# A change to a kernel

A Trainium2 kernel in raw Bass. Each change is traced through the code before it is run; then its result is given, and at the end why.

## The inputs

From the reference program:

~~~python
kernel_name = 'mk_macaron_d4_jaxref_r8_9ecdd6'
~~~

The reference program's inputs, by name, type and shape:

~~~text
L0_attn_x: float32 [4, 512, 128]
L0_attn_wq: float32 [128, 128]
L0_attn_bq: float32 [128]
L0_attn_wu: float32 [128, 128]
L0_attn_bu: float32 [128]
L0_ffn_router_w: float32 [128, 8]
L0_ffn_w0_kernel: float32 [8, 128, 688]
L0_ffn_w1_kernel: float32 [8, 128, 688]
L0_ffn_wo_kernel: float32 [8, 688, 128]
L1_attn_attention_mask: int32 [4, 512]
L1_attn_Wk: float32 [128, 128]
L1_attn_bk: float32 [128]
L1_attn_Wka: float32 [128, 128]
L1_attn_bka: float32 [128]
L1_attn_Wv: float32 [128, 128]
L1_attn_bv: float32 [128]
L1_attn_gamma: float32 [128]
L1_attn_beta: float32 [128]
L1_ffn_w1_w: float32 [512, 128]
L1_ffn_w1_s: float32 [512]
L1_ffn_w2_w: float32 [512, 128]
L1_ffn_w2_s: float32 [512]
L1_ffn_h1_w: float32 [512, 512]
L1_ffn_h1_s: float32 [512]
L1_ffn_h2_w: float32 [512, 512]
L1_ffn_h2_s: float32 [512]
L1_ffn_w3_w: float32 [128, 512]
L1_ffn_w3_s: float32 [128]
L2_attn_Wq: float32 [128, 128]
L2_attn_bq: float32 [128]
L2_attn_Wk: float32 [128, 128]
L2_attn_bk: float32 [128]
L2_attn_Wv: float32 [128, 128]
L2_attn_bv: float32 [128]
L2_attn_Wo: float32 [128, 128]
L2_attn_bo: float32 [128]
L2_ffn_Wr: float32 [128, 8]
L2_ffn_br: float32 [8]
L2_ffn_W_up: float32 [4, 128, 341]
L2_ffn_b_up: float32 [4, 341]
L2_ffn_W_down: float32 [8, 341, 128]
L2_ffn_b_down: float32 [8, 128]
L3_attn_w_q: float32 [128, 128]
L3_attn_w_k: float32 [128, 128]
L3_attn_w_v: float32 [128, 128]
L3_attn_w_o: float32 [128, 128]
L3_ffn_Wr: float32 [128, 8]
L3_ffn_br: float32 [8]
L3_ffn_W1: float32 [8, 128, 512]
L3_ffn_b1: float32 [8, 512]
L3_ffn_W2: float32 [8, 512, 256]
L3_ffn_b2: float32 [8, 256]
L3_ffn_W3: float32 [8, 256, 128]
L3_ffn_b3: float32 [8, 128]
~~~

## The kernel

This version passes the check below. Parts that the changes do not touch are left out, as marked.

~~~python
from contextlib import ExitStack
import numpy as np
import concourse.bass as bass
from concourse import mybir
ALU = mybir.AluOpType
ACT = mybir.ActivationFunctionType
F32 = mybir.dt.float32
BF16 = mybir.dt.bfloat16
F32R = mybir.dt.float32r
I32 = mybir.dt.int32
U32 = mybir.dt.uint32
X = mybir.AxisListType.X
EPS = 1e-5
NT = 16
CHUNKS = 4
FH = 688
L0T = [(i * 128, min(128, FH - i * 128)) for i in range(6)]
FM = 341
L2T = [(0, 128), (128, 128), (256, 85)]
LAST = 12
class Signal:
    def __init__(self, sem):
        self.sem, self.n, self.value, self.counted = sem, 0, {}, False
    def tick(self, *key):
        self.n += 1
        self.value[key] = self.n
        return self.sem, 1
    def land(self, *key):
        self.n += 16
        self.value[key] = self.n
        return self.sem, 16
    def at(self, *key):
        return self.sem, self.value[key] if self.counted else 1
    def now(self):
        return self.sem, self.n
class Queue:
    def __init__(self, e, counting=False):
        self.e, self.passed, self.counting = e, {}, counting
    def wait_ge(self, sem, value):
        if value and self.passed.get(sem.name, 0) < value:
            self.passed[sem.name] = value
            self.e.wait_ge(sem, value)
class Counting:
    def __getattr__(self, name):
        return lambda *a, **k: self
class Stage:
    def __init__(self, pe, act, dve, pool, sp, banks=None, free=None):
# ... lines 48 to 58 stand in the diff
def mm3(e, o, l, r, start=True, stop=True):
    e.matmul(o, l[0], r[0], start=start, stop=False)
    e.matmul(o, l[0], r[1], start=False, stop=False)
    return e.matmul(o, l[1], r[0], start=False, stop=stop)
def build(nc, ins, out):
    ctx = ExitStack()
    with ctx:
        signals = []
        def signal(name):
            signals.append(Signal(ctx.enter_context(nc.semaphore(name))))
            return signals[-1]
        sb = lambda n, s, d=F32: ctx.enter_context(nc.sbuf_tensor(n, s, d))
        wide = [ctx.enter_context(nc.psum_tensor(f"bank{i}", [128, 1024], F32))[:, :] for i in range(4)]
        bank = [wide[i // 2][:, i % 2 * 512:i % 2 * 512 + 512] for i in range(8)]
# ... lines 73 to 76 left out
        XN, XNr = zip(*[pair(f"xn{i}", [128, NT, 128]) for i in range(2)])
        XT, XTr = zip(*[pair(f"xT{i}", [128, 2048]) for i in range(2)])
# ... lines 79 to 84 left out
        mem = {"n": 0, "used": [], "tensors": {}}
        def take(name, n, dt=F32):
            size = -(-n * (2 if dt == BF16 else 4) // 64) * 64
# ... lines 88 to 95 left out
        def twin(name, n):
            a = take(name, n)
            mem["n"] += 1
            return a, nc.alloc_sbuf_tensor_at(f"{name}l{mem['n']}", [128, n], F32R, offset=mem["used"][-1][0])[:, :]
        def fine(name, n):
            return take(name + "h", n, F32R), take(name + "l", n, F32R)
        def part(pair, *at):
            return [z[at] for z in pair]
        def cF(name):
            a, b = CF_AT[name]
            return cf[:, a:b]
# ... lines 107 to 110 left out
        identb, tri, onesb = cB("ident"), cB("tri"), cB("ones")
        te3 = lambda z: z.rearrange("p (t e) -> p t e", e=8)
# ... lines 113 to 117 left out
        pre_in = [signal("pre_in0"), signal("pre_in1")]
        step, steppool = signal("dve_step"), signal("pool_step")
# ... lines 120 to 122 left out
        feat, xt_set, route_mm, logits = (signal(n) for n in ("feat", "xt_set", "route_mm", "logits"))
        exp_set = signal("exp_set")
        w_hi, w_set, w_lo, x_hi, x_set, x_lo = (signal(n) for n in ("w_hi", "w_set", "w_lo", "x_hi", "x_set", "x_lo"))
        mask_set, rank, slot_set, one_hot, dispatched = (signal(n) for n in ("mask_set", "rank", "slot_set", "one_hot", "dispatched"))
        up_done, gelu_set, down_done, y_done = (signal(n) for n in ("up_done", "gelu_set", "down_done", "y_done"))
        def transpose(e, o, i):
            p = i.shape[0]
            return e.transpose(o, i, ident[0:p, 0:p] if i.dtype == F32 else identb[0:p, 0:p])
# ... lines 131 to 175 left out
        def finish_pe(q, m, c, stage, pre):
            if m < LAST:
                if c == 3:
                    pre.pe(q)
                if m != 4 and c >= 2:
                    features_pe(q, m, c - 2, stage)
        def finish_act(q, m, c, stage, pre):
            if m < LAST:
                if c == 3:
                    pre.act(q)
                if m != 4 and c >= 2:
                    features_act(q, m, c - 2, stage)
                    pre.halve_act(q, c - 2)
        def finish_dve(q, m, c, pre, ready=None):
            if m < LAST:
                if c == 3:
                    pre.dve(q)
                if c > 0:
                    norm_dve(q, m, c - 1)
                q.wait_ge(*(ready or xsum.at(m, c)))
                stats_dve(q, m, c, x, var)
# ... lines 197 to 285 left out
            def halve_act(q, c):
                q.wait_ge(*xn_set.at(m, c))
                q.e.copy(part(hi, c), part(xn, c)).then_inc(*x_hi.tick(m, c))
            def halve_pool(q, c):
                q.wait_ge(*x_hi.at(m, c))
                q.e.tensor_tensor(part(lo, c), part(xn, c), part(hi, c).bitcast(F32), ALU.subtract).then_inc(*x_lo.tick(m, c))
            return Pre(sp, (hi, lo), route=rw, halve_act=halve_act, halve_pool=halve_pool)
        def l0_ffn(n, pre, prepare):
# ... lines 294 to 476 left out
                def up(i, f):
                    fn = L0T[f][1]
                    if 6 * i + f >= 4:
                        q.wait_ge(*hid_set.at(n, *divmod(6 * i + f - 4, 6)))
                    q.wait_ge(*up_done.at(n, i, f))
                    e.activation(qr[(6 * i + f) % 4][0:fn, :], up_bank(i, f)[0][0:fn, :], ACT.Gelu_apprx_tanh, bias=0.0,
                                 scale=1.0).then_inc(*gelu_set.tick(n, i, f))
                def down(i):
                    if i >= 4:
                        q.wait_ge(*turned.at(n, "eo", i // 2 - 2, 1))
                    q.wait_ge(*down_done.at(n, i))
                    e.copy(eoT[i // 2 % 2].rearrange("p (g s c) -> p g s c", g=8, s=2)[:, :, i % 2, :],
                           bank[6].rearrange("p (g c) -> p g c", g=8)).then_inc(*eo_set.tick(n, i))
# ... lines 490 to 527 left out
                def chain(a):
                    a.then_inc(*step.tick())
                    q.wait_ge(*step.now())
# ... lines 531 to 571 left out
                def low(i, f):
                    fn, r = L0T[f][1], ring(i, f)
                    q.wait_ge(*hid_hi.at(n, i, f))
                    e.tensor_tensor(hid[1][r][0:fn, :], qr[(6 * i + f) % 4][0:fn, :], hid[0][r][0:fn, :].bitcast(F32),
                                    ALU.subtract).then_inc(*hid_set.tick(n, i, f))
# ... lines 577 to 630 left out
            def pool(q):
                e = q.e
                def split_in(i, k):
                    w, low = w_in[i % 3][k]
                    q.wait_ge(*w_hi.at(n, i, k))
                    e.tensor_tensor(low, w, wh[i % 2][k].bitcast(F32), ALU.subtract).then_inc(*w_lo.tick(n, i, k))
                def split_out(i):
                    w, low = w_out[i % 2]
# ... lines 639 to 642 left out
                def high(i, f):
                    fn = L0T[f][1]
# ... lines 645 to 666 left out
            def sp(q):
                e = q.e
                def load_in(i):
# ... lines 670 to 673 left out
                    w0, w1 = (ins[f"L0_ffn_w{k}_kernel"][i] for k in range(2))
# ... lines 675 to 677 left out
                def load_out(i):
                    if i >= 2:
                        q.wait_ge(*down_done.at(n, i - 2))
# ... lines 681 to 691 left out
                q.wait_ge(*down_done.at(n, 7))
# ... lines 693 to 695 left out
                nxt.late(q)
            def free(q, what):
                if what == "logits":
                    q.wait_ge(*gates_set.at(n, 3, 1))
                else:
                    q.wait_ge(*(mul_set.at(n, 7, 5) if what < 2 else xt_set.at(m, what - 2)))
            stage = Stage(pe, act, dve, pool, sp, {0: 4, 1: 5, 2: 4, 3: 5, "logits": 6}, free)
            return stage, nxt
# ... lines 704 to 714 stand in the diff
                for s in ("w1", "w2"):
                    e.dma_start(raw[s], ins[s + "T"]).then_inc(*pre_in[m % 2].land(m))
                for s in ("h1", "h2"):
                    e.dma_start(v4(raw[s]), ins[s + "T"].rearrange("(k p) n -> p k n", p=128)).then_inc(*pre_in[m % 2].land(m))
                for i, s in enumerate(("w1_s", "w2_s", "h1_s", "h2_s")):
                    e.dma_start(sc[:, i, :], ins[s]).then_inc(*pre_in[m % 2].land(m))
                e.dma_start(v4(w3), ins["w3T"].rearrange("(k p) n -> p k n", p=128)).then_inc(*pre_in[m % 2].land(m))
                e.dma_start(s3, ins["L1_ffn_w3_s"].partition_broadcast(128)).then_inc(*pre_in[m % 2].land(m))
            def act(q):
                q.wait_ge(*pre_in[m % 2].at(m))
                for s in raw:
                    q.e.copy(W[s][0], raw[s]).then_inc(*w_hi.tick(m, s))
            def dve(q):
                q.wait_ge(*pre_in[m % 2].at(m))
# ... lines 729 to 748 stand in the diff
            uses = []
            for s, c in steps:
                uses += [(k, c, f) for f in range(4) for k in (("a", "b") if s == "up" else (s,))]
            place, before = turns(uses, 6)
            quick = [(s, c, f) for s, c in steps if s in ("up", "h1") for f in range(4)]
            q_at, q_before = turns(quick, 3)
            refills = [(s, c) for s, c in steps if s in ("up", "h1")]
            h_at, h_before = turns(refills, 3)
            wcol = lambda s, o: part(W[s], slice(None), slice(o, o + 128))
            hcol = lambda i, k: part(hr[i], slice(None), slice(k * 512, (k + 1) * 512))
            gone = {"a": gelu_set, "b": l1_q, "h1": gelu_set, "h2": gelu_set, "down": step}
            def pe(q):
                e = q.e
                def claim(use):
                    if before[use]:
                        q.wait_ge(*gone[before[use][0]].at(n, *before[use]))
                    return bank[place[use]]
                def up(c):
                    q.wait_ge(*w_set.at(n, "w2"))
                    q.wait_ge(*x_set.at(n, c))
                    for f in range(4):
                        p = claim(("a", c, f))
                        mm3(e, p, wcol("w1", f * 128), xx[c % 2]).then_inc(*up_done.tick(n, c, f))
                        p = claim(("b", c, f))
                        mm3(e, p, wcol("w2", f * 128), xx[c % 2]).then_inc(*l1_b.tick(n, c, f))
# ... lines 774 to 782 left out
                def down(c):
# ... lines 784 to 797 left out
            def act(q):
# ... lines 799 to 803 left out
                def claim(s, c, f):
                    b = q_before[s, c, f]
                    if b:
                        q.wait_ge(*(l1_h if b[0] == "up" else l1_g).at(n, *b[1:]))
                    return tr[q_at[s, c, f]]
# ... lines 809 to 823 left out
                def h1(c):
# ... lines 825 to 831 left out
                def h2(c):
# ... lines 833 to 848 left out
            def dve(q):
# ... lines 850 to 856 left out
                def up(c):
                    for f in range(4):
# ... lines 859 to 861 left out
                        e.scalar_tensor_tensor(t, bank[place["b", c, f]], sc[:, 1, f:f + 1], t, ALU.mult, ALU.mult).then_inc(*l1_q.tick(n, "b", c, f))
# ... lines 863 to 867 left out
                def h1(c):
# ... lines 869 to 871 left out
                def down(c):
                    for j in range(4):
# ... lines 874 to 876 left out
                        e.scalar_tensor_tensor(y, bank[place["down", c, j]][:, 0:128], 0.5, s3, ALU.mult, ALU.mult).then_inc(*step.tick(n, "down", c, j))
                        q.wait_ge(*step.now())
                        e.tensor_tensor(x[:, t, :], x[:, t, :], y, ALU.add).then_inc(*xsum.tick(*tile_key(m, t)))
                    finish_dve(q, m, c, nxt)
                q.wait_ge(*pre_in[n % 2].at(n))
                halve_x(0)
                for s, c in steps:
                    if s == "up":
                        up(c)
                    elif s == "h1":
                        h1(c)
# ... lines 888 to 897 stand in the diff
                nxt.late(q)
            def free(q, what):
                if what == "logits":
                    q.wait_ge(*xsum.at(m, 3))
                elif what >= 2:
                    q.wait_ge(*xt_set.at(m, what - 2))
# ... lines 904 to 907 left out
        def pre_l1_attn(m):
            wk, wka, wv, cols = take("wk", 128), take("wka", 128), take("wv", 128), take("cols", 5)
            vals, kw, kk = (take(s, 2048) for s in ("vals", "kw", "kk"))
            keys = [take("keys", 512) for _ in range(2)]
            xn, xT = XN[m % 2], XT[m % 2]
# ... lines 913 to 923 left out
            def claim(q, use):
                b = before[use]
                if b:
                    q.wait_ge(*{"x": w4_xt, "k": key_set, "v": key_set, "w": key_set, "o": xsum}[b[0]].at(
                        *((m + 1, b[1]) if b[0] == "o" else b)))
                return bank[place[use]]
# ... lines 930 to 970 left out
            def act(q):
                project_act(q, 0)
            def dve(q):
                q.wait_ge(*pre_in[m % 2].at(m))
                q.e.tensor_scalar(cols[:, 3:4], cols[:, 3:4], 128 ** -0.5, None, ALU.mult).then_inc(*step.tick("bias"))
                turn_dve(q, 0)
# ... lines 977 to 980 left out
        def l1_attn(n, pre, prepare):
            m = n + 1
            xn = XN[n % 2]
            cols, vals, kw, kk, place, claim, turn_pe, turn_dve, project_pe, project_act, project_pool = pre.buf
            cum, pr = take("cum", 2048), take("pr", 2048)
            nxt = prepare(m)
            ones = cF("onesrow")
# ... lines 988 to 1002 left out
            def act(q):
                for c in range(CHUNKS):
                    if c + 1 < CHUNKS:
                        project_act(q, c + 1)
                    if c > 0:
                        finish_act(q, m, c - 1, stage, nxt)
                finish_act(q, m, CHUNKS - 1, stage, nxt)
# ... lines 1010 to 1038 left out
            def pool(q):
                for c in range(CHUNKS):
                    if c + 1 < CHUNKS:
                        project_pool(q, c + 1)
                    if c > 0:
                        finish_pool(q, m, c - 1, nxt)
                finish_pool(q, m, CHUNKS - 1, nxt)
            def sp(q):
                nxt.sp(q)
                for c in range(CHUNKS):
                    finish_sp(q, m, c)
                nxt.late(q)
            def free(q, what):
                if what != "logits" and what >= 2:
# ... lines 1053 to 1239 stand in the diff
                    a.then_inc(*step.tick())
                    q.wait_ge(*step.now())
                q.wait_ge(*logits.at(n))
                q.wait_ge(*pre_in[n % 2].at(n))
                lg = te3(lg_sb[:, :])
                chain(e.tensor_tensor(tmp, lg, wrb.unsqueeze(1).to_broadcast([128, NT, 8]), ALU.add))
                router_dve(q, n, tmp, raw, tmp, mx)
                chain(e.memset(sel[0][:, 3, :], 0.0))
                r4 = raw.unsqueeze(1).to_broadcast([128, 3, NT, 8])
                for s, bit in enumerate(bits):
                    now, lo = sel[s % 2], sel[s % 2][:, 3, :]
                    for j in range(3):
                        a = e.tensor_scalar(cand[:, j, :].bitcast(I32), lo.bitcast(I32), (j + 1) << bit, None, ALU.bitwise_or)
                    chain(a)
                    e.tensor_tensor(cmpb.rearrange("p (j t e) -> p j t e", j=3, e=8), r4, cand.unsqueeze(2).to_broadcast([128, 3, NT, 8]),
                                    ALU.is_ge).then_inc(*found.tick(n, s))
                    q.wait_ge(*counted.at(n, s))
                    chain(e.tensor_reduce(cnt.rearrange("p (j e) -> p j e", e=8),
                                          bank[3][:, 0:384].rearrange("p (j t e) -> p j e t", j=3, e=8), X, ALU.add))
# ... lines 1259 to 1328 stand in the diff
                nxt.late(q)
            def free(q, what):
                if what == "logits":
                    q.wait_ge(*gelu_set.at(n, 15, 2))
                else:
                    q.wait_ge(*(gelu_set.at(n, 15, 2) if what < 2 else xt_set.at(m, what - 2)))
            stage = Stage(pe, act, dve, pool, sp, {0: 0, 1: 1, 2: 0, 3: 1, "logits": 2}, free)
            return stage, nxt
        pr_mm, pr_q, pr_k, pr_v, pr_eq, pr_ek, pr_bias = (signal("lin_" + n) for n in ("mm", "q", "k", "v", "eq", "ek", "bias"))
# ... lines 1338 to 1351 left out
        def l2_attn(n, pre, prepare):
            m = n + 1
            xT = XT[n % 2]
# ... lines 1355 to 1369 left out
            def pe(q):
                e = q.e
                def claim(use):
                    b = before[use]
                    if b:
                        q.wait_ge(*gone[b[0]].at(*((m, b[1]) if b[0] == "out" else (b[1],))))
                    return bank[place[use]]
# ... lines 1377 to 1469 left out
            def pool(q):
# ... lines 1471 to 1477 left out
                    q.wait_ge(*pre_in[n % 2].at(n))
                    e.tensor_tensor(xc, xc, bc4(bob), ALU.add).then_inc(*pr_bias.tick(c))
                project(0)
# ... lines 1481 to 1486 stand in the diff
            def sp(q):
                nxt.sp(q)
                for c in range(CHUNKS):
                    finish_sp(q, m, c)
                nxt.late(q)
            def free(q, what):
                if what == "logits":
                    q.wait_ge(*xsum.at(m, 3))
                elif what >= 2:
                    q.wait_ge(*xt_set.at(m, what - 2))
# ... lines 1497 to 1506 left out
        def pre_l3(m):
            wr, wrb = take("wr", 8), take("wrb", 8)
            def sp(q):
                q.e.dma_start(wr, ins["L3_ffn_Wr"]).then_inc(*pre_in[m % 2].land(m))
                q.e.dma_start(wrb, ins["L3_ffn_br"].partition_broadcast(128)).then_inc(*pre_in[m % 2].land(m))
            return Pre(sp, wrb, route=wr)
        def l3_ffn(n, pre, prepare):
            m = n + 1
            NTL, EARLY = 15, 2
            xn, wrb = XN[n % 2], pre.buf
# ... lines 1517 to 1520 left out
            tmp, mask, mh, wi, cmp8 = (te3(take(s, 128)) for s in ("tmp", "mask", "mh", "wi", "cmp"))
            mx, vm, te, slf, here = (take(s, 16) for s in ("mx", "vm", "te", "slf", "here"))
            mb = take("mb", 128, BF16)
            tot, ahead = take("tot", 128), take("ahead", 128)
# ... lines 1525 to 1535 left out
            et = lambda z: z.rearrange("p (e t) -> p e t", e=8)
# ... lines 1537 to 1547 left out
            def claim(q, use):
                b = before[use]
                if b:
                    q.wait_ge(*gone[b[0]].at(n, *b[1:]))
                return place[use]
            def pe(q):
# ... lines 1554 to 1578 left out
                def down(i):
# ... lines 1580 to 1588 left out
                def last(i):
# ... lines 1590 to 1647 left out
                def chain(a):
                    a.then_inc(*step.tick())
                    q.wait_ge(*step.now())
# ... lines 1651 to 1661 left out
                chain(e.tensor_tensor_scan(cum, cF("onesrow")[:, 0:8], n8, 0.0, ALU.mult, ALU.add))
# ... lines 1663 to 1704 left out
                    e.tensor_tensor(yr[i % 2], place["last", i, 0][:, 0:256].rearrange("p (h n) -> p h n", h=2),
                                    wb[i % 4][4].unsqueeze(1).to_broadcast([128, 2, 128]), ALU.add).then_inc(*l3_y.tick(n, i, 0))
# ... lines 1707 to 1814 left out
            def act(q):
                q.wait_ge(*qk_mm.at(m, 0))
                q.e.activation(full, bank[7], ACT.Identity, bias=bcol, scale=1.0).then_inc(*qk_full.tick(m, 0))
                q.wait_ge(*qk_rem.at(m, 0))
                q.e.copy(parts[1], rem).then_inc(*qk_second.tick(m, 0))
                q.wait_ge(*qk_rest.at(m, 0))
                q.e.copy(parts[2], rem).then_inc(*qk_third.tick(m, 0))
# ... lines 1822 to 2337 left out
        nxt = first_pre = prepare(0)
# ... lines 2339 to 2442 left out
    for part in range(3):
# ... lines 2444 to 2448 left out
        at, o = {}, 0
# ... lines 2450 to 2456 left out
    for part in range(3):
# ... lines 2458 to 2472 left out
def kernel(**inputs):
# ... lines 2474 to 2482 left out
    for f, (f0, fn) in enumerate(L2T):
# ... lines 2484 to 2489 left out
    ins = {n: nc.dram_tensor(f"in_{n}", a.shape, mybir.dt.from_np(a.dtype), kind="ExternalInput").ap()
           for n, a in arrays.items()}
    ins["scratch"] = nc.dram_tensor("scratch", (2, 16, 24, 2048), BF16, kind="Internal").ap()
    ins["sorted_x"] = nc.dram_tensor("sorted_x", (3840, 128), F32, kind="Internal").ap()
    ins["sorted_y"] = nc.dram_tensor("sorted_y", (3840, 128), F32, kind="Internal").ap()
# ... lines 2495 to 2498 left out
~~~

## The check

Each version is built for the chip and then run in the instruction-level simulator with its race detector on. The run must end, and the outputs must be finite and agree with the reference within bounds. A version can fail by a data race, a semaphore race, a deadlock, NaN or inf, wrong values, a read of memory that it has not written, or a refusal by the build. The simulator fills memory that was never written with NaN and refuses most reads of bytes that still belong to an earlier tile.

## Change 1, to the kernel above

~~~diff
--- before.py
+++ after.py
@@ -48,11 +48,11 @@
         self.pe, self.act, self.dve, self.pool, self.sp = pe, act, dve, pool, sp
         self.banks, self.free = banks, free
 class Pre:
-    def __init__(self, sp, buf, pe=None, act=None, dve=None, pool=None, late=None, route=None, halve_act=None, halve_pool=None):
+    def __init__(self, sp, buf, pe=None, act=None, dve=None, pool=None, late=None, route=None, early=None, halve_act=None, halve_pool=None):
         nothing = lambda q: None
         none = lambda q, c: None
         self.sp, self.buf, self.route = sp, buf, route
-        self.halve_act, self.halve_pool = halve_act or none, halve_pool or none
+        self.early, self.halve_act, self.halve_pool = (f or none for f in (early, halve_act, halve_pool))
         self.pe, self.act, self.dve, self.pool, self.late = (f or nothing for f in (pe, act, dve, pool, late))
 def turns(uses, n):
     return ({u: i % n for i, u in enumerate(uses)}, {u: uses[i - n] if i >= n else None for i, u in enumerate(uses)})
@@ -704,11 +704,11 @@
         l1_b, l1_q, l1_h_hi, l1_h = (signal(n) for n in ("l1_b", "l1_q", "l1_h_hi", "l1_h"))
         l1_mid, l1_g_hi, l1_g = (signal(n) for n in ("l1_mid", "l1_g_hi", "l1_g"))
         def pre_l1(m):
-            n0 = len(mem["used"])
-            raw = {"w1": take("w1raw", 512), "w2": take("w2raw", 512), "h1": take("h1raw", 2048), "h2": take("h2raw", 2048)}
-            passing = mem["used"][n0:]
             w3, sc, s3 = take("w3_", 512), take("sc", 16).rearrange("p (a f) -> p a f", a=4), take("s3_", 128)
-            W = {s: fine(s + "_", 512 if s[0] == "w" else 2048) for s in raw}
+            size = {"w1": 512, "w2": 512, "h1": 2048, "h2": 2048}
+            both = {s: twin(s + "_", size[s]) for s in size}
+            raw = {s: both[s][0] for s in size}
+            W = {s: (take(s + "h", size[s], F32R), both[s][1]) for s in size}
             v4 = lambda z: z.rearrange("p (k n) -> p k n", k=4)
             def sp(q):
                 e = q.e
@@ -729,20 +729,17 @@
                 for s in raw:
                     q.wait_ge(*w_hi.at(m, s))
                     q.e.tensor_tensor(W[s][1], raw[s], W[s][0].bitcast(F32), ALU.subtract).then_inc(*w_set.tick(m, s))
-            return Pre(sp, (v4(w3), sc, s3, W, passing), act=act, dve=dve)
+            return Pre(sp, (v4(w3), sc, s3, W), act=act, dve=dve)
         def l1_ffn(n, pre, prepare):
             m = n + 1
             xT = XT[n % 2]
-            w3, sc, s3, W, passing = pre.buf
+            w3, sc, s3, W = pre.buf
             xx = [fine("xx", 512) for _ in range(2)]
             hr = [fine("h", 2048) for _ in range(3)]
             tr = [take("q", 512) for _ in range(3)]
             last = [take("g", 2048).rearrange("p (k n) -> p k n", k=4) for _ in range(2)]
             tmp = take("tmp", 512)
-            kept = mem["used"]
-            mem["used"] = [u for u in kept if u not in passing]
             nxt = prepare(m)
-            mem["used"] = kept
             steps = [("up", 0), ("h1", 0)]
             for c in range(CHUNKS):
                 steps += [("up", c + 1)] * (c + 1 < CHUNKS) + [("h2", c)] + [("h1", c + 1)] * (c + 1 < CHUNKS) + [("down", c)]
@@ -888,10 +885,11 @@
                     elif s == "down":
                         down(c)
             def pool(q):
+                for k in range(4):
+                    nxt.early(q, k)
                 for c in range(CHUNKS):
                     finish_pool(q, m, c, nxt)
             def sp(q):
-                q.wait_ge(*w_set.at(n, "h2"))
                 nxt.sp(q)
                 for c in range(CHUNKS):
                     finish_sp(q, m, c)
@@ -1053,187 +1051,150 @@
                     q.wait_ge(*xt_set.at(m, what - 2))
             stage = Stage(pe, act, dve, pool, sp, {0: 6, 1: 7, 2: 6, 3: 7, "logits": 5}, free)
             return stage, nxt
-        wd_load = signal("wd_load")
-        l2_x = signal("l2_x")
-        l2_m_hi, l2_m_first, l2_m_top, l2_m_end = (signal(n) for n in ("l2_m_hi", "l2_m_first", "l2_m_top", "l2_m_end"))
-        found, counted, gate_set, gate_turn, gate_row = (signal(n) for n in ("found", "counted", "gate_set", "gate_turn", "gate_row"))
-        biased, l2_add = signal("biased"), signal("l2_add")
+        l2_m_hi, l2_m_lo, l2_y = (signal(n) for n in ("l2_m_hi", "l2_m_lo", "l2_y"))
+        found, counted, gate_set = (signal(n) for n in ("found", "counted", "gate_set"))
+        l2_add = signal("l2_add")
         def pre_l2(m):
-            wr, wrb, wu = take("wr", 8), take("wrb", 8), take("wu", 4 * FM)
+            wr, wrb = take("wr", 8), take("wrb", 8)
             bu = take("bu", 12).rearrange("p (g f) -> p g f", g=4)
-            whu = fine("wu", 4 * FM)
+            wu, wul = twin("wu", 4 * FM)
+            wd, wdl = twin("wd", 3 * 8 * 128)
+            wuh, wdh = take("wuh", 4 * FM, F32R), take("wdh", 3 * 8 * 128, F32R)
+            wdv = wd.rearrange("p (f e n) -> p f e n", f=3, e=8)
+            hi, lo = XNr[1 - m % 2], XTr[1 - m % 2]
+            cut = lambda z, c: z[:, c * 512:(c + 1) * 512]
             def sp(q):
                 e = q.e
+                e.dma_start(wu.rearrange("p (g f) -> p g f", g=4), ins["L2_ffn_W_up"].rearrange("g p f -> p g f")).then_inc(*pre_in[m % 2].land(m))
+                for i in range(8):
+                    e.dma_start(wdv[:, 0:2, i, :], ins["L2_ffn_W_down"][i, 0:256].rearrange("(f p) n -> p f n", p=128)).then_inc(*pre_in[m % 2].land(m))
+                e.dma_start(wdv[0:85, 2, :, :], ins["L2_ffn_W_down"][:, 256:FM].rearrange("e p n -> p e n")).then_inc(*pre_in[m % 2].land(m))
+                e.dma_start(wdv[85:86, 2, :, :], ins["L2_ffn_b_down"].rearrange("(a e) n -> a e n", a=1)).then_inc(*pre_in[m % 2].land(m))
                 e.dma_start(wr, ins["L2_ffn_Wr"]).then_inc(*pre_in[m % 2].land(m))
                 e.dma_start(wrb, ins["L2_ffn_br"].partition_broadcast(128)).then_inc(*pre_in[m % 2].land(m))
-                e.dma_start(wu.rearrange("p (g f) -> p g f", g=4), ins["L2_ffn_W_up"].rearrange("g p f -> p g f")).then_inc(*pre_in[m % 2].land(m))
                 e.dma_start(bu[:, :, :], ins["bup"]).then_inc(*pre_in[m % 2].land(m))
-            def act(q):
+            def early(q, k):
+                e = q.e
                 q.wait_ge(*pre_in[m % 2].at(m))
-                q.e.copy(whu[0], wu).then_inc(*w_hi.tick(m))
-            def dve(q):
-                q.wait_ge(*w_hi.at(m))
-                q.e.tensor_tensor(whu[1], wu, whu[0].bitcast(F32), ALU.subtract).then_inc(*w_set.tick(m))
-            return Pre(sp, (wrb, bu, whu), act=act, dve=dve, route=wr)
+                if k == 0:
+                    e.tensor_copy(wuh, wu).then_inc(*w_lo.tick(m, "up high"))
+                    q.wait_ge(*w_lo.now())
+                    e.tensor_tensor(wul, wu, wuh.bitcast(F32), ALU.subtract).then_inc(*w_lo.tick(m, "up"))
+                else:
+                    r, o = slice(0, 128 if k < 3 else 86), slice((k - 1) * 1024, k * 1024)
+                    e.tensor_copy(wdh[r, o], wd[r, o]).then_inc(*w_lo.tick(m, "down high", k))
+                    q.wait_ge(*w_lo.now())
+                    e.tensor_tensor(wdl[r, o], wd[r, o], wdh[r, o].bitcast(F32), ALU.subtract).then_inc(*w_lo.tick(m, "down", k))
+            def halve_act(q, c):
+                q.wait_ge(*xt_set.at(m, c))
+                q.e.copy(cut(hi, c), cut(XT[m % 2], c)).then_inc(*x_hi.tick(m, c))
+            def halve_pool(q, c):
+                q.wait_ge(*x_hi.at(m, c))
+                q.e.tensor_tensor(cut(lo, c), cut(XT[m % 2], c), cut(hi, c).bitcast(F32), ALU.subtract).then_inc(*x_lo.tick(m, c))
+            return Pre(sp, (wrb, bu, (wuh, wul), (wdh, wdl), (hi, lo)), route=wr, early=early, halve_act=halve_act, halve_pool=halve_pool)
         def l2_ffn(n, pre, prepare):
             m = n + 1
-            xn, xT = XN[n % 2], XT[n % 2]
-            wrb, bu, whu = pre.buf
-            wd = take("wd", 3 * 8 * 128)
-            passing = mem["used"][-1:]
-            wdv = wd.rearrange("p (f e n) -> p f e n", f=3, e=8)
-            bd = take("bd", 128)
-            raw, tmp, eq, gt, gate = (te3(take(s, 128)) for s in ("raw", "tmp", "eq", "gt", "gate"))
+            SAVED = 11
+            wrb, bu, whu, whd, xs = pre.buf
+            raw, tmp, gate = (te3(take(s, 128)) for s in ("raw", "tmp", "gate"))
             mx, cnt, need = take("mx", 16), take("cnt", 24), take("need", 8)
             cmpb = take("cmp", 384, BF16)
-            whd = fine("wd", 3 * 8 * 128)
-            xx = [fine("xx", 512) for _ in range(2)]
-            mid = [take("mid", 3 * 512) for _ in range(10)]
-            hl = [fine("mid", 3 * 512) for _ in range(2)]
+            mid = [take("mid", 3 * 512) for _ in range(2)]
+            hl = [fine("mid", 3 * 512) for _ in range(3)]
+            ysb = [take("ysb", 1024) for _ in range(SAVED)]
             sel = [take("sel", 32).rearrange("p (j e) -> p j e", e=8) for _ in range(2)]
             cand = take("cand", 24).rearrange("p (j e) -> p j e", e=8)
             tot, ahead = take("tot", 128), take("ahead", 128)
-            gT = xn[:, :, :].rearrange("p t n -> p (t n)")
-            kept = mem["used"]
-            mem["used"] = [u for u in kept if u not in passing]
             nxt = prepare(m)
-            mem["used"] = kept
             cmp_t = lambda o: cmpb[:, o:o + 128].rearrange("p (t e) -> p t e", e=8)
             b8 = lambda z: z.unsqueeze(1).to_broadcast([128, NT, 8])
             bits = list(range(28, -1, -2))
+            rows = lambda f: 128 if f < 2 else 85
             ups = [(i, f) for i in range(16) for f in range(3)]
             up_at = {u: k for k, u in enumerate(ups)}
-            ups_in = [ups[2 * s:2 * s + 2] for s in range(15)]
-            ups_at = [ups[30 + 3 * i:33 + 3 * i] for i in range(6)]
-            outs = []
+            order, counts, since = [("up", *u) for u in ups[0:6]], 0, 9.0
             for i in range(16):
                 for j in range(4):
-                    outs += ([("b", i, j)] if i % 4 == 1 else []) + [("y", i, j)]
-            y_at, y_before = turns(outs, 5)
-            y_bank = lambda u: bank[(6, 7, 3, 4, 5)[y_at[u]]]
-            def up_pe(q, i, f):
-                e, c, g = q.e, i // 4, i % 4
-                f0, fn = L2T[f]
-                k = up_at[i, f]
-                q.wait_ge(*l2_x.at(n, c))
-                q.wait_ge(*w_set.at(n))
-                if k >= 3:
-                    q.wait_ge(*gelu_set.at(n, *ups[k - 3]))
-                mm3(e, bank[k % 3][0:fn, :], part(whu, slice(None), slice(g * FM + f0, g * FM + f0 + fn)), xx[c % 2]).then_inc(*up_done.tick(n, i, f))
-            def up_act(q, i, f):
-                c, g = i // 4, i % 4
-                if g == 0 and f == 0 and c + 1 < CHUNKS:
-                    halve_x_act(q, c + 1)
-                fn = L2T[f][1]
-                if i >= 10:
-                    q.wait_ge(*(l2_m_first if i < 12 else l2_m_top).at(n, i - 10))
-                    q.wait_ge(*l2_m_end.at(n, i - 10))
-                q.wait_ge(*up_done.at(n, i, f))
-                q.wait_ge(*pre_in[n % 2].at(n))
-                q.e.activation(mid[i % 10][0:fn, f * 512:(f + 1) * 512], bank[up_at[i, f] % 3][0:fn, :], ACT.Silu,
-                               bias=bu[0:fn, g, f:f + 1]).then_inc(*gelu_set.tick(n, i, f))
-            def halve_x_act(q, c):
-                if c >= 2:
-                    q.wait_ge(*up_done.at(n, 4 * c - 5, 2))
-                q.e.copy(xx[c % 2][0], xT[:, c * 512:(c + 1) * 512]).then_inc(*x_hi.tick(n, c))
-            def halve_x_pool(q, c):
-                q.wait_ge(*x_hi.at(n, c))
-                q.e.tensor_tensor(xx[c % 2][1], xT[:, c * 512:(c + 1) * 512], xx[c % 2][0].bitcast(F32), ALU.subtract).then_inc(*l2_x.tick(n, c))
-            def halve_mid_act(q, i):
-                h, s = hl[i % 2][0], mid[i % 10]
-                if i >= 2:
-                    q.wait_ge(*down_done.at(n, i - 2, 3))
-                q.wait_ge(*gelu_set.at(n, i, 2))
-                q.e.copy(h[:, 0:1024], s[:, 0:1024]).then_inc(*l2_m_hi.tick(n, i, 0))
-                q.e.copy(h[0:85, 1024:], s[0:85, 1024:]).then_inc(*l2_m_hi.tick(n, i, 1))
-            def halve_mid(q, i, rows, cut, k, done):
-                h, l = hl[i % 2]
-                q.wait_ge(*l2_m_hi.at(n, i, k))
-                q.e.tensor_tensor(l[rows, cut], mid[i % 10][rows, cut], h[rows, cut].bitcast(F32), ALU.subtract).then_inc(*done.tick(n, i))
-            def halve_top(q, i):
-                halve_mid(q, i, slice(0, 128), slice(0, 1024), 0, l2_m_first if i < 2 else l2_m_top)
-            def halve_end(q, i):
-                halve_mid(q, i, slice(0, 85), slice(1024, 1536), 1, l2_m_end)
-            def down_rows(i):
-                return slice(0, 128 if i < 4 else 85), slice(i * 512, (i + 1) * 512)
+                    for item, size in [(("down", i, j), 1.25)] + ([(("up", i + 2, j), 0.7)] if i + 2 < 16 and j < 3 else []):
+                        if since > 2.6 and counts < 16:
+                            order.append(("count", counts, 0))
+                            counts, since = counts + 1, 0.0
+                        order.append(item)
+                        since += size
+                order.append(("end", i, 0))
+            y_bank = lambda i, p: bank[4 + (2 * i + p) % 4]
             def pe(q):
                 e = q.e
-                def count(s, cols):
+                def count(s):
                     q.wait_ge(*found.at(n, s))
-                    e.matmul(bank[3][:, 0:cols], onesb, cmpb[:, 0:cols], start=True, stop=True).then_inc(*counted.tick(n, s))
-                for s in range(15):
-                    count(s, 384)
-                    for u in ups_in[s]:
-                        up_pe(q, *u)
-                count(15, 128)
-                q.wait_ge(*found.at(n, "ties"))
-                e.matmul(bank[4][:, 0:128], tri, cmpb[:, 128:256], start=True, stop=True)
-                e.matmul(bank[5][:, 0:128], onesb, cmpb[:, 128:256], start=True, stop=True).then_inc(*counted.tick(n, "ties"))
-                def claim(use):
-                    b = y_before[use]
-                    if b:
-                        q.wait_ge(*l2_add.at(n, *b))
-                    return y_bank(use)
-                for i in range(16):
-                    c, g = i // 4, i % 4
-                    q.wait_ge(*(l2_m_first if i < 2 else l2_m_top).at(n, i))
-                    q.wait_ge(*l2_m_end.at(n, i))
-                    q.wait_ge(*w_lo.at(n))
-                    for j in range(4):
-                        t = 4 * c + j
-                        if (i, j) == (0, 3):
-                            q.wait_ge(*gate_set.at(n))
-                            for k in range(CHUNKS):
-                                p = bank[4 + k % 2]
-                                if k >= 2:
-                                    q.wait_ge(*gate_row.at(n, k - 2))
-                                for z in range(4):
-                                    a = transpose(e, p[0:8, z * 128:(z + 1) * 128], gate[:, 4 * k + z, :])
-                                a.then_inc(*gate_turn.tick(n, k))
-                        if g == 1:
-                            p = claim(("b", i, j))
-                            q.wait_ge(*gate_row.at(n, 3))
-                            e.matmul(p[:, 0:128], gT[0:8, t * 128:(t + 1) * 128], bd[0:8, :], start=True, stop=True).then_inc(*biased.tick(n, i, j))
-                        p = claim(("y", i, j))
-                        if (i, j) == (0, 2):
-                            q.wait_ge(*found.at(n, "last"))
-                        if (i, j) == (0, 3) or (i, j) == (1, 0):
-                            q.wait_ge(*gate_row.at(n, 3))
-                        for f, (f0, fn) in enumerate(L2T):
-                            o, w = f * 512 + j * 128, f * 1024 + g * 256
-                            a = mm3(e, p[:, 0:256], part(hl[i % 2], slice(0, fn), slice(o, o + 128)), part(whd, slice(0, fn), slice(w, w + 256)),
-                                    start=(f == 0), stop=(f == 2))
-                        a.then_inc(*down_done.tick(n, i, j))
-                    if i < 6:
-                        for u in ups_at[i]:
-                            up_pe(q, *u)
-                    if g == 3:
-                        finish_pe(q, m, c, stage, nxt)
+                    if s < 15:
+                        a = e.matmul(bank[3][:, 0:384], onesb, cmpb[:, 0:384], start=True, stop=True)
+                    else:
+                        e.matmul(bank[3][:, 0:256], onesb, cmpb[:, 0:256], start=True, stop=True)
+                        a = e.matmul(bank[3][:, 256:384], tri, cmpb[:, 128:256], start=True, stop=True)
+                    a.then_inc(*counted.tick(n, s))
+                def up(i, f):
+                    g, k = i % 4, up_at[i, f]
+                    o, fn = g * FM + L2T[f][0], rows(f)
+                    cut = slice(i // 4 * 512, i // 4 * 512 + 512)
+                    q.wait_ge(*x_lo.at(n, i // 4))
+                    q.wait_ge(*w_lo.at(n, "up"))
+                    if k >= 3:
+                        q.wait_ge(*gelu_set.at(n, *ups[k - 3]))
+                    mm3(e, bank[k % 3][0:fn, :], part(whu, slice(None), slice(o, o + fn)),
+                        part(xs, slice(None), cut)).then_inc(*up_done.tick(n, i, f))
+                def down(i, j):
+                    p = y_bank(i, j // 2)[:, j % 2 * 256:j % 2 * 256 + 256]
+                    if j % 2 == 0 and i >= 2:
+                        q.wait_ge(*(l2_y.at(n, i - 2, j // 2) if i - 2 < SAVED else l2_add.at(n, i - 2, 1, j + 1)))
+                    for f in range(3):
+                        fn = rows(f) + (f == 2)
+                        o, w = f * 512 + j * 128, f * 1024 + i % 4 * 256
+                        q.wait_ge(*l2_m_lo.at(n, i, f))
+                        q.wait_ge(*w_lo.at(n, "down", f + 1))
+                        a = mm3(e, p, part(hl[i % 3], slice(0, fn), slice(o, o + 128)), part(whd, slice(0, fn), slice(w, w + 256)),
+                                start=(f == 0), stop=(f == 2))
+                    a.then_inc(*down_done.tick(n, i, j))
+                for s, i, k in order:
+                    if s == "count":
+                        count(i)
+                    elif s == "up":
+                        up(i, k)
+                    elif s == "down":
+                        down(i, k)
+                    elif i == 13:
+                        for c in range(3):
+                            finish_pe(q, m, c, stage, nxt)
+                finish_pe(q, m, 3, stage, nxt)
             def act(q):
                 e = q.e
                 router_act(q, n, tmp)
-                halve_x_act(q, 0)
-                for s in range(15):
-                    for u in ups_in[s]:
-                        up_act(q, *u)
-                    if 4 <= s < 10:
-                        r, o = down_rows(s - 4)
-                        q.wait_ge(*wd_load.at(n))
-                        e.copy(whd[0][r, o], wd[r, o]).then_inc(*w_hi.tick(n, s - 4))
-                    if s in (10, 12):
-                        halve_mid_act(q, s // 2 - 5)
-                for i in range(16):
-                    if i == 0:
-                        for k in range(CHUNKS):
-                            q.wait_ge(*gate_turn.at(n, k))
-                            e.copy(gT[0:8, k * 512:(k + 1) * 512], bank[4 + k % 2][0:8, :]).then_inc(*gate_row.tick(n, k))
-                    if i < 6:
-                        for u in ups_at[i]:
-                            up_act(q, *u)
-                    if i + 2 < 16:
-                        halve_mid_act(q, i + 2)
-                    if i % 4 == 3:
-                        finish_act(q, m, i // 4, stage, nxt)
+                for h, l in hl:
+                    e.copy(h[64:128, 1024:1536], cF("onesrow")[64:128, :]).then_inc(*l2_m_hi.tick(n, "ones"))
+                def up(i, f):
+                    fn, o = rows(f), slice(f * 512, (f + 1) * 512)
+                    z = mid[i % 2][0:fn, o]
+                    if i >= 2:
+                        q.wait_ge(*l2_m_lo.at(n, i - 2, f))
+                    q.wait_ge(*up_done.at(n, i, f))
+                    e.activation(z, bank[up_at[i, f] % 3][0:fn, :], ACT.Silu, bias=bu[0:fn, i % 4, f:f + 1]).then_inc(*gelu_set.tick(n, i, f))
+                    if i >= 3:
+                        q.wait_ge(*down_done.at(n, i - 3, 3))
+                    q.wait_ge(*l2_m_hi.at(n, "ones"))
+                    q.wait_ge(*gelu_set.now())
+                    e.copy(hl[i % 3][0][0:fn, o], z).then_inc(*l2_m_hi.tick(n, i, f))
+                def save(i, p):
+                    q.wait_ge(*down_done.at(n, i, 2 * p + 1))
+                    e.copy(ysb[i][:, p * 512:(p + 1) * 512], y_bank(i, p)).then_inc(*l2_y.tick(n, i, p))
+                for s, i, k in order:
+                    if s == "up":
+                        up(i, k)
+                    elif s == "down" and k % 2 == 1 and i < SAVED:
+                        save(i, k // 2)
+                    elif s == "end" and i == 13:
+                        for c in range(3):
+                            finish_act(q, m, c, stage, nxt)
+                finish_act(q, m, 3, stage, nxt)
             def dve(q):
                 e = q.e
                 def chain(a):
@@ -1259,70 +1220,55 @@
                     chain(e.scalar_tensor_tensor(now[:, 0:3, :], cnt.rearrange("p (j e) -> p j e", e=8), 256.0, cand, ALU.is_ge, ALU.mult))
                     chain(e.tensor_reduce(sel[1 - s % 2][:, 3, :], now.rearrange("p j e -> p e j"), X, ALU.max))
                 lo = sel[1][:, 3, :]
-                chain(e.tensor_tensor(gt, raw, b8(lo), ALU.is_gt))
-                chain(e.tensor_tensor(eq, raw, b8(lo), ALU.is_equal))
-                e.tensor_copy(cmp_t(0), gt).then_inc(*found.tick(n, 15))
-                e.tensor_copy(cmp_t(128), eq).then_inc(*found.tick(n, "ties"))
+                gt, eq = cmp_t(0), cmp_t(128)
+                e.tensor_tensor(gt, raw, b8(lo), ALU.is_gt)
+                e.tensor_tensor(eq, raw, b8(lo), ALU.is_equal).then_inc(*found.tick(n, 15))
                 q.wait_ge(*counted.at(n, 15))
+                et = lambda z: z.rearrange("p (e t) -> p e t", e=8)
+                chain(e.tensor_copy(et(tot), bank[3][:, 128:256].rearrange("p (t e) -> p e t", e=8)))
                 chain(e.tensor_reduce(cnt[:, 0:8], bank[3][:, 0:128].rearrange("p (t e) -> p e t", e=8), X, ALU.add))
-                e.tensor_scalar(need, cnt[:, 0:8], -1.0, 256.0, ALU.mult, ALU.add).then_inc(*found.tick(n, "last"))
-                q.wait_ge(*counted.at(n, "ties"))
-                et = lambda z: z.rearrange("p (e t) -> p e t", e=8)
-                chain(e.tensor_copy(et(tot), bank[5][:, 0:128].rearrange("p (t e) -> p e t", e=8)))
+                e.tensor_scalar(need, cnt[:, 0:8], -1.0, 256.0, ALU.mult, ALU.add)
                 chain(e.tensor_tensor_scan(ahead, cF("scanreset"), tot, 0.0, ALU.mult, ALU.add))
                 chain(e.tensor_tensor(ahead, ahead, tot, ALU.subtract))
-                chain(e.tensor_tensor(tmp, te3(bank[4][:, 0:128]), ahead.rearrange("p (e t) -> p t e", e=8), ALU.add))
-                q.wait_ge(*found.now())
+                chain(e.tensor_tensor(tmp, te3(bank[3][:, 256:384]), ahead.rearrange("p (e t) -> p t e", e=8), ALU.add))
                 chain(e.tensor_tensor(tmp, tmp, b8(need), ALU.is_lt))
                 chain(e.tensor_tensor(tmp, tmp, eq, ALU.mult))
-                chain(e.tensor_tensor(gt, gt, tmp, ALU.add))
-                e.scalar_tensor_tensor(gate, gt, 0.5, raw, ALU.mult, ALU.mult).then_inc(*gate_set.tick(n))
-                q.wait_ge(*gate_set.now())
+                chain(e.tensor_tensor(tmp, gt, tmp, ALU.add))
+                chain(e.scalar_tensor_tensor(gate, tmp, 0.5, raw, ALU.mult, ALU.mult))
                 for i in range(16):
                     c, g = i // 4, i % 4
-                    for j in range(4):
-                        t = 4 * c + j
-                        if g == 1:
-                            q.wait_ge(*biased.at(n, i, j))
-                            e.tensor_tensor(x[:, t, :], x[:, t, :], y_bank(("b", i, j))[:, 0:128], ALU.add).then_inc(*l2_add.tick(n, "b", i, j))
-                            q.wait_ge(*l2_add.now())
-                        q.wait_ge(*down_done.at(n, i, j))
-                        p = y_bank(("y", i, j))
-                        chain(e.scalar_tensor_tensor(x[:, t, :], p[:, 0:128], gate[:, t, 2 * g:2 * g + 1], x[:, t, :], ALU.mult, ALU.add))
-                        a = e.scalar_tensor_tensor(x[:, t, :], p[:, 128:256], gate[:, t, 2 * g + 1:2 * g + 2], x[:, t, :], ALU.mult, ALU.add)
-                        a.then_inc(*l2_add.tick(n, "y", i, j))
-                    if i + 2 < 16:
-                        halve_top(q, i + 2)
+                    for h in range(2):
+                        for j in range(4):
+                            t = 4 * c + j
+                            y = ysb[i][:, j * 256:(j + 1) * 256] if i < SAVED else y_bank(i, j // 2)[:, j % 2 * 256:j % 2 * 256 + 256]
+                            if h == 0:
+                                q.wait_ge(*(l2_y.at(n, i, j // 2) if i < SAVED else down_done.at(n, i, j | 1)))
+                            if h == 1 or g > 0:
+                                q.wait_ge(*l2_add.at(n, i - 1 + h, 1 - h, j))
+                            e.scalar_tensor_tensor(x[:, t, :], y[:, h * 128:h * 128 + 128], gate[:, t, 2 * g + h:2 * g + h + 1], x[:, t, :],
+                                                   ALU.mult, ALU.add).then_inc(*l2_add.tick(n, i, h, j))
                     if g == 3:
-                        finish_dve(q, m, c, nxt, ready=l2_add.at(n, "y", i, 3))
+                        finish_dve(q, m, c, nxt, ready=l2_add.at(n, i, 1, 3))
             def pool(q):
                 e = q.e
-                halve_x_pool(q, 0)
-                for s in range(15):
-                    if any(i % 4 == 0 and f == 0 and i // 4 + 1 < CHUNKS for i, f in ups_in[s]):
-                        halve_x_pool(q, [i // 4 + 1 for i, f in ups_in[s] if i % 4 == 0 and f == 0][0])
-                    if 4 <= s < 10:
-                        r, o = down_rows(s - 4)
-                        q.wait_ge(*w_hi.at(n, s - 4))
-                        a = e.tensor_tensor(whd[1][r, o], wd[r, o], whd[0][r, o].bitcast(F32), ALU.subtract)
-                        a.then_inc(*(w_lo.tick(n) if s == 9 else steppool.tick()))
-                    if s in (10, 12):
-                        halve_top(q, s // 2 - 5)
-                        halve_end(q, s // 2 - 5)
-                for i in range(16):
-                    if i < 6 and any(k % 4 == 0 and f == 0 and k // 4 + 1 < CHUNKS for k, f in ups_at[i]):
-                        halve_x_pool(q, [k // 4 + 1 for k, f in ups_at[i] if k % 4 == 0 and f == 0][0])
-                    if i + 2 < 16:
-                        halve_end(q, i + 2)
-                    if i % 4 == 3:
-                        finish_pool(q, m, i // 4, nxt)
+                for k in range(3):
+                    q.wait_ge(*l2_m_hi.at(n, "ones"))
+                    o = slice(1024, 1536)
+                    e.tensor_tensor(hl[k][1][64:128, o], cF("onesrow")[64:128, :], cF("onesrow")[64:128, :], ALU.subtract).then_inc(*steppool.tick())
+                q.wait_ge(*steppool.now())
+                def low(i, f):
+                    fn, o = rows(f), slice(f * 512, (f + 1) * 512)
+                    h, l = hl[i % 3]
+                    q.wait_ge(*l2_m_hi.at(n, i, f))
+                    e.tensor_tensor(l[0:fn, o], mid[i % 2][0:fn, o], h[0:fn, o].bitcast(F32), ALU.subtract).then_inc(*l2_m_lo.tick(n, i, f))
+                for s, i, k in order:
+                    if s == "up":
+                        low(i, k)
+                    elif s == "end" and i in (9, 11, 13):
+                        finish_pool(q, m, (i - 9) // 2, nxt)
+                finish_pool(q, m, 3, nxt)
             def sp(q):
-                e = q.e
-                for i in range(8):
-                    e.dma_start(wdv[:, 0:2, i, :], ins["L2_ffn_W_down"][i, 0:256].rearrange("(f p) n -> p f n", p=128)).then_inc(*wd_load.land(n))
-                e.dma_start(wdv[0:85, 2, :, :], ins["L2_ffn_W_down"][:, 256:FM].rearrange("e p n -> p e n")).then_inc(*wd_load.land(n))
-                e.dma_start(bd[0:8, :], ins["L2_ffn_b_down"]).then_inc(*wd_load.land(n))
-                q.wait_ge(*w_lo.at(n))
+                q.wait_ge(*found.at(n, 0))
                 nxt.sp(q)
                 for c in range(CHUNKS):
                     finish_sp(q, m, c)
@@ -1481,6 +1427,7 @@
                 for c in range(CHUNKS):
                     if c + 1 < CHUNKS:
                         project(c + 1)
+                    nxt.early(q, c)
                     if c > 0:
                         finish_pool(q, m, c - 1, nxt)
                 finish_pool(q, m, CHUNKS - 1, nxt)
~~~

### Trace

1. The hunks, in the diff's order.
- `Pre` gains `early`, default `none(q, c)`.
- `pre_l1`: raw weights become `twin` buffers whose F32R alias is the low half. `passing` goes.
- `l1_ffn`: no list juggling. Pool calls `nxt.early` for k = 0..3. SP loses `w_set.at(n, "h2")`.
- Signals `wd_load`, `l2_x`, `biased`, the gate ones and others go; `l2_m_lo` and `l2_y` come.
- `pre_l2`: loads wu, wd and the bias row 85, splits them on Pool, and halves x into `XNr`/`XTr[1 - m % 2]`.
- `l2_ffn`: new `order` list, y banks 4..7, `ysb` for 11 steps, 3 `hl`, 2 `mid`, counts in bank 3, bias folded into row 85.
- SP waits `found.at(n, 0)`. `l2_attn` Pool calls `nxt.early(q, c)`.

2. Twin in `pre_l1`. ACT copies `raw[s]` to `W[s][0]` and ticks `w_hi`. DVE waits for it, then writes `W[s][1]` over `raw[s]` elementwise with the same pattern. Does anyone read raw later? The printed readers are only these two. An fp32 two-tensor op has no two-port mode (the Trainium skill, VectorE perf modes), so each element is read before its own write.

3. The removed SP wait. `nxt.sp(q)` now issues with nothing in front of it. Could the loads land in memory that stage n-1 still reads? `passing` no longer exists, so the current raw buffers are not reused. For stage n-1 the order would come from `finish_sp` or the driver, both left out. The printed `l1_attn` and `l2_attn` `sp` also begin with `nxt.sp(q)`. After an `l1_ffn` of about 143 KiB, the 62.5 KiB old `pre_l1` could hardly have missed that memory, which points to an order in the unseen lines. This stays a residual risk.

4. Space. New `l1_ffn`: pre 2048+64+512+20480+20480 = 43584; own 8192+49152+6144+16384+2048 = 81920; next `pre_l2` 64+64+64+5504+12288+5504+12288 = 35776. The sum is 161280 bytes. `l2_ffn` is 35776+98176 = 133952, against about 153280 before. XN, XT and x add 40960, so stage 5 stands at 202240 of about 212992. The constants are left out, so the total cannot be formed.

5. `early`. Pool waits `pre_in.at(m)`, copies wu to `wuh`, waits `w_lo.now()`, then subtracts into the twin. For k = 3, `r` is 0:86 and covers the bias row loaded at `wdv[85:86, 2, :, :]`. Trips k = 0..3 give keys "up" and "down" 1..3, and PE waits `w_lo.at(n, "down", f + 1)`, f = 0..2. Both stages that precede `l2_ffn` make four calls. All printed `w_lo` ticks are on Pool, so the semaphore has one incrementer.

6. x halves. For m = 6, hi is XN[1] and lo is XT[1], the current stage's own xT. Can `halve_pool(c)` overwrite a chunk still to be read? It follows `x_hi`, then `xt_set(m, c)`, then the norm, then the sum of chunk c, which follows the `up(c)` that read the halves of xT chunk c in `xx`. In stage 6 the norm of chunk c writes XN[1], but only after `l2_add(n, 4c+3, 1, 3)`, itself after all ups of chunk c. Both directions close. `cut(hi, c)` needs a flat XNr; `pair` is left out.

7. Order list. The first six ups are i = 0, 1. `since` = 9.0 puts count 0 before `down(0,0)`. By hand: count 1 before up(2,1), count 2 before down(0,3), count 3 before down(1,1), count 4 before up(3,2), count 5 before up(4,0), count 6 before down(2,2), count 7 before down(3,0). At 7.1 units per i and about 2.95 per count, count 15 falls near i = 6. All 16 fit.

8. Banks at the stage start. Ups write banks 0..2 before `found(0)`. Stage 5 data there is read before the chunk 3 sums, and PE's own features of chunk 3 depend on those. Its logits bank is in a left-out line. Downs write banks 4..7; could features or logits still sit there? Count 0 waits `found.at(n, 0)`, and DVE reaches that after `logits.at(n)`. That wait comes before `down(0,0)` on PE.

9. Rings. Up k = 3 waits `gelu_set` of k = 0. `mid[i % 2]` at i = 2 waits `l2_m_lo(0, f)`. `hl[i % 3]` at i = 3 waits `down_done(0, 3)`, and Pool's low write follows that through `l2_m_hi`. Last trip, i = 15: `down_done(12, 3)` and `l2_m_lo(13, f)`. `y_bank(i, p)` repeats at i + 2: down(2,0) waits `l2_y(0,0)`; down(12) waits `l2_y(10)`; down(13,0) waits `l2_add(11,1,1)` and down(13,2) waits `l2_add(11,1,3)`. DVE waits `down_done(i, j | 1)`, so no half-bank is read while its other half is written.

10. Deadlock question. Pool stops at end 9 for chunk 0. By then it has done low(11), and count 15 is long past, so DVE can obtain the gate and y(0..3). Pool at end 11 has done low(13); chunk 1 uses only saved y. Down(13) needs adds of i = 11, whose downs need low(11). Up(15) lies inside down(13), so `gelu_set(15, 2)` precedes the finishes at end 13 on ACT and PE. ACT's save(0,0) follows up(2,0), which PE issues after down(0,0) with no need for the save. No cycle appears.

11. Bias row. ACT writes ones to `h[64:128, 1024:1536]`, ticks, and waits "ones" before the copies of rows 0:85. Pool writes zeros in the low half and waits `steppool.now()`. Row 85 is thus 1 and 0, and PE reads rows 0:86 for f = 2. The product adds b_down before the gate, equal to the old gate-times-bias sum. Two groups share a bank, j even then odd: the second `start` clears bits, not data (the Trainium skill, PSUM), and the first group is complete.

12. Selection tail. gt and eq go to `cmpb`; `found(15)` rides on the second write, both on in-order DVE. Bank 3 columns 128:256 hold the totals and 256:384 the tri product, as DVE reads them. `need` has no own wait, but three chained later instructions complete before its reader. `cmpb` is free since `counted(14)` was waited for.

13. Bias `bu` on ACT lost its `pre_in` wait. `up_done` follows `w_lo("up")`, which Pool ticks after the full `pre_in` value, so the bytes have landed. Adds: h = 0 waits `l2_add(i-1, 1, j)` when g > 0, h = 1 waits `l2_add(i, 0, j)`, so each x update follows the last one.

14. Weighing. No printed line yields a fault. What remains is unseen: the constants' size, the shape of `XNr`, stage 5's logits bank, and the order behind `nxt.sp` in `l1_ffn`. The riskiest new access is the y banks 4..7 written with no wait for i < 2, closed by count 0's `q.wait_ge(*found.at(n, s))` standing before the first down. The forecast is a pass.

Verdict before the run: it passes the check (chance of passing: 75 in 100).

### Result

The version passed the check. It also gave the right result on a Trainium2 chip.

## Why change 1 passed

A near version failed with a data race:

~~~text
PsumBankConflict: PSUM bank conflict (core 0): DVE READ(bank3) and the earlier PE WRITE(bank3) both use PSUM bank 6, partitions 0-31, and nothing orders them: the earlier instruction is PE instruction #4403 and engine DVE is only synchronized with PE instructions through #4391.
Prior Instruction I-18605 :  PE Matmult out=[dt.float32@bank3_set+256:[[1024, 128], [1, 256]]] in=[dt.float32r@wdh242_294_set+2816:[[3072, 86], [1, 256]], dt.float32r@midl257_309_set+1152:[[1536, 86], [1, 128]]] start_tensor_calc=False stop_tensor_calc=True tile_size=(128, 128) tile_position=(0, 0)  update:S[down_done]++1
[cut]
~~~

From that version to this one:

~~~diff
--- before.py
+++ after.py
@@ -1243,5 +1243,5 @@
                             y = ysb[i][:, j * 256:(j + 1) * 256] if i < SAVED else y_bank(i, j // 2)[:, j % 2 * 256:j % 2 * 256 + 256]
                             if h == 0:
-                                q.wait_ge(*(l2_y.at(n, i, j // 2) if i < SAVED else down_done.at(n, i, j)))
+                                q.wait_ge(*(l2_y.at(n, i, j // 2) if i < SAVED else down_done.at(n, i, j | 1)))
                             if h == 1 or g > 0:
                                 q.wait_ge(*l2_add.at(n, i - 1 + h, 1 - h, j))
~~~

The easiest place to break is the direct read of PSUM for `i >= SAVED`, i = 11 to 15. `down(i, j)` puts two j values into halves of one bank: `p = y_bank(i, j // 2)[:, j % 2 * 256:j % 2 * 256 + 256]`. DVE must not read the even half while PE fills the odd half. The line that prevents this is `down_done.at(n, i, j | 1)`: DVE waits for the odd group before it touches either half.

The near version waited for `down_done.at(n, i, j)`. Its message names a DVE read of bank 6 and a PE write at `bank3_set+256`, the upper half. The weight offset 2816 = 2048 + 768 gives f = 2, g = 3; the left offset 1152 = 1024 + 128 gives j = 1. With g = 3, i is 11 or 15. DVE is synchronized through #4391 and the write is #4403, 12 later. That fits three matmuls of `up(13, 0)` and nine of `down(11, 1)`, so i is likely 11 and the read that of j = 0.

The rule is in the message and in the Trainium skill's PSUM page: two engines in one bank and quadrant conflict even at disjoint columns. For i < 11, ACT's `save` already waits for `down_done.at(n, i, 2 * p + 1)`. Reuse of a bank two steps later is held by `l2_y` or `l2_add(i - 2, 1, j + 1)`.

The trace in hindsight. Step 9 decided it: it quotes the `j | 1` wait and says no half-bank is read while its other half is written. Step 14 ranked the first use of banks 4 to 7 as riskier, a different place from the one the near run exposed.

One number is false. Step 7 says "about 2.95 per count"; the placement repeats every three i, 21.3 units for 7 counts, about 3.04. Count 15 still falls inside i = 6, before `up(8, 1)`. Step 1 is also too broad in saying that the gate signals go: `gate_turn` and `gate_row` go, while `gate_set` is still declared.

Steps 3, 4, 6 and 8 leaned on left-out lines: the order before `nxt.sp(q)`, the size of the constants, the shape from `pair`, and the earlier stage's logits bank. The pass settles that the space suffices and the views build, and that the simulator found no race in the rest.

To carry over. When matmul groups for several indices are packed into halves of one PSUM bank and another engine reads them directly, check that its wait covers the last group written to that bank, and not only the group it reads.
